# Regrouping of the jobs into expert sets, and placement of each set's expert tiles in the static engine order

A Trainium2 kernel in raw Bass, reviewed for correctness before it was run.

## The reference

~~~python
import numpy as np
import jax
import jax.numpy as jnp
def _softmax(x, axis=-1):
    return jax.nn.softmax(x, axis=axis)
def _gelu(x):
    return jax.nn.gelu(x, approximate=True)
def _silu(x):
    return jax.nn.silu(x)
def _sigmoid(x):
    return jax.nn.sigmoid(x)
def _layernorm(x, axis=-1, eps=1e-05):
    m = jnp.mean(x, axis=axis, keepdims=True)
    v = jnp.var(x, axis=axis, keepdims=True)
    return (x - m) / jnp.sqrt(v + eps)
def _scatter_add(tgt, idx, src, axis=0):
    return tgt.at[idx].add(src)
def _segment_sum(src, seg, n):
    return jax.ops.segment_sum(src, seg, n)
kernel_name = 'mk_macaron_d1_jaxref_r8_e9f776'
def setup_inputs(seed: int=0):
    np.random.seed(seed)
    _w = jnp.asarray
    def _L0_attn_setup():
        import jax, jax.numpy as jnp
        import numpy as np
        DILATION_RATE = 4
        SEGMENT_SIZE = 64
        key = jax.random.key(seed)
        x = jax.random.normal(key, (4, 1024, 128), dtype=jnp.float32)
        return {'x': x}
    _L0_attn_in = _L0_attn_setup()
    def _L0_ffn_setup():
        import jax, jax.numpy as jnp
        import numpy as np
        B, S, D, H, E, K, F = (1, 128, 128, 16, 8, 2, 512)
        def layernorm(x, g, b, eps=1e-05):
            m = x.mean(-1, keepdims=True)
            v = ((x - m) ** 2).mean(-1, keepdims=True)
            return (x - m) * jax.lax.rsqrt(v + eps) * g + b
        key = jax.random.key(seed)
        ks = jax.random.split(key, 8)
        n = lambda k, shape, sc: jax.random.normal(k, shape, dtype=jnp.float32) * sc
        return {'x': n(ks[0], (B, S, D), 1.0), 'w_qkv': n(ks[1], (D, 3 * D), D ** (-0.5)), 'w_o': n(ks[2], (D, D), D ** (-0.5)), 'g1': jnp.ones((D,), jnp.float32), 'b1': jnp.zeros((D,), jnp.float32), 'wg': n(ks[3], (D, E), D ** (-0.5)), 'w1': n(ks[4], (E, D, F), D ** (-0.5)), 'bb1': jnp.zeros((E, F), jnp.float32), 'w2': n(ks[5], (E, F, D), F ** (-0.5)), 'bb2': jnp.zeros((E, D), jnp.float32), 'g2': jnp.ones((D,), jnp.float32), 'b2': jnp.zeros((D,), jnp.float32)}
    _L0_ffn_in = _L0_ffn_setup()
    _d = {'L0_attn_x': _L0_attn_in['x'], 'L0_ffn_w_qkv': _L0_ffn_in['w_qkv'], 'L0_ffn_w_o': _L0_ffn_in['w_o'], 'L0_ffn_g1': _L0_ffn_in['g1'], 'L0_ffn_b1': _L0_ffn_in['b1'], 'L0_ffn_wg': _L0_ffn_in['wg'], 'L0_ffn_w1': _L0_ffn_in['w1'], 'L0_ffn_bb1': _L0_ffn_in['bb1'], 'L0_ffn_w2': _L0_ffn_in['w2'], 'L0_ffn_bb2': _L0_ffn_in['bb2'], 'L0_ffn_g2': _L0_ffn_in['g2'], 'L0_ffn_b2': _L0_ffn_in['b2']}
    _x0 = _d['L0_attn_x']
    _d['L0_attn_x'] = jax.random.normal(jax.random.fold_in(jax.random.key(seed), 1), (16, 256, 128), dtype=_x0.dtype)
    del _x0
    return _d
def reference(L0_attn_x, L0_ffn_w_qkv, L0_ffn_w_o, L0_ffn_g1, L0_ffn_b1, L0_ffn_wg, L0_ffn_w1, L0_ffn_bb1, L0_ffn_w2, L0_ffn_bb2, L0_ffn_g2, L0_ffn_b2):
    def _L0_attn_ref(x):
        import jax, jax.numpy as jnp
        import numpy as np
        DILATION_RATE = 4
        SEGMENT_SIZE = 64
        r, seg = (DILATION_RATE, SEGMENT_SIZE)
        B, S, D = x.shape
        n = S // r
        g = n // seg
        scale = 1.0 / jnp.sqrt(jnp.asarray(D, dtype=x.dtype))
        xs = x.reshape(B, g, seg, r, D)
        scores = jnp.einsum('bgqrd,bgkrd->brgqk', xs, xs) * scale
        probs = jax.nn.softmax(scores, axis=-1)
        out = jnp.einsum('brgqk,bgkrd->bgqrd', probs, xs)
        return out.reshape(B, S, D) / r
    def _L0_ffn_ref(x, w_qkv, w_o, g1, b1, wg, w1, bb1, w2, bb2, g2, b2):
        import jax, jax.numpy as jnp
        import numpy as np
        B, S, D, H, E, K, F = (1, 128, 128, 16, 8, 2, 512)
        def layernorm(x, g, b, eps=1e-05):
            m = x.mean(-1, keepdims=True)
            v = ((x - m) ** 2).mean(-1, keepdims=True)
            return (x - m) * jax.lax.rsqrt(v + eps) * g + b
        b, s, d = x.shape
        hd = d // H
        qkv = x @ w_qkv
        q, k, v = jnp.split(qkv, 3, axis=-1)
        to_heads = lambda t: t.reshape(b, s, H, hd).transpose(0, 2, 1, 3)
        q, k, v = (to_heads(q), to_heads(k), to_heads(v))
        scores = jnp.einsum('bhqd,bhkd->bhqk', q, k) / jnp.sqrt(jnp.float32(hd))
        causal = jnp.tril(jnp.ones((s, s), bool))
        scores = jnp.where(causal, scores, jnp.finfo(scores.dtype).min)
        attn = jax.nn.softmax(scores, axis=-1)
        o = jnp.einsum('bhqk,bhkd->bhqd', attn, v)
        o = o.transpose(0, 2, 1, 3).reshape(b, s, d) @ w_o
        h = layernorm(x + o, g1, b1)
        probs = jax.nn.softmax(h @ wg, axis=-1)
        topv, topi = jax.lax.top_k(probs, K)
        topv = topv / topv.sum(-1, keepdims=True)
        w = (topv[..., None] * jax.nn.one_hot(topi, E, dtype=h.dtype)).sum(-2)
        h1 = jax.nn.gelu(jnp.einsum('bsd,edf->ebsf', h, w1) + bb1[:, None, None, :])
        y = jnp.einsum('ebsf,efd->ebsd', h1, w2) + bb2[:, None, None, :]
        moe = jnp.einsum('ebsd,bse->bsd', y, w)
        return layernorm(h + moe, g2, b2)
    x = L0_attn_x
    x = x + 0.5 * _L0_ffn_ref(_layernorm(x, axis=-1), L0_ffn_w_qkv, L0_ffn_w_o, L0_ffn_g1, L0_ffn_b1, L0_ffn_wg, L0_ffn_w1, L0_ffn_bb1, L0_ffn_w2, L0_ffn_bb2, L0_ffn_g2, L0_ffn_b2)
    x = x + _L0_attn_ref(_layernorm(x, axis=-1))
    x = x + 0.5 * _L0_ffn_ref(_layernorm(x, axis=-1), L0_ffn_w_qkv, L0_ffn_w_o, L0_ffn_g1, L0_ffn_b1, L0_ffn_wg, L0_ffn_w1, L0_ffn_bb1, L0_ffn_w2, L0_ffn_bb2, L0_ffn_g2, L0_ffn_b2)
    return x
_drawn_inputs = setup_inputs
def setup_inputs(seed=0):
    import zlib
    import numpy as np
    out = dict(_drawn_inputs(seed))
    spreads = {'L0_ffn_g1': (1.0, 0.2),
     'L0_ffn_b1': (0.0, 0.1),
     'L0_ffn_bb1': (0.0, 0.303),
     'L0_ffn_bb2': (0.0, 0.1),
     'L0_ffn_g2': (1.0, 0.2),
     'L0_ffn_b2': (0.0, 0.1)}
    factors = {}
    for name, (base, spread) in spreads.items():
        noise = np.random.default_rng([zlib.crc32(name.encode()), seed]).standard_normal(out[name].shape)
        drawn = base * np.exp(spread * noise) if base else spread * noise
        out[name] = jnp.asarray(drawn.astype(out[name].dtype))
    for name, factor in factors.items():
        out[name] = (out[name] * factor).astype(out[name].dtype)
    return out
~~~

## The kernel before

This version passed the check below.

Parts that the change does not touch are left out, as marked.

~~~python
from contextlib import ExitStack
import concourse.bass as bass
from concourse import mybir
ALU = mybir.AluOpType
ACT = mybir.ActivationFunctionType
AX = mybir.AxisListType
F32 = mybir.dt.float32
BF16 = mybir.dt.bfloat16
U32 = mybir.dt.uint32
I32 = mybir.dt.int32
P = 128
SEQS, S, D = 16, 256, 128
HEADS, HD = 16, 8
E, F = 8, 512
RATE = 4
PHASE = S // RATE
CHUNKS = SEQS // 2
TOK = 2 * S
TT = TOK // P
FC = F // P
GROUPS = 4
EPS = 1e-5
MASKED = -1e30
SLOT = 32
BLOCKS = S // SLOT
JOBS = 2 * CHUNKS
SET_SIZES = (2, 2, 2, 2, 2, 2, 2, 2)
SETS = len(SET_SIZES)
FIRST_JOB = tuple(sum(SET_SIZES[:s]) for s in range(SETS + 1))
SET_OF = tuple(s for s in range(SETS) for _ in range(SET_SIZES[s]))
SET_TT = max(SET_SIZES) * TT
BATCH = 3
def set_tiles(s):
    return (2 * SET_SIZES[s] * TT * P + E * (P - 1)) // P
def set_batches(s):
    return -(-set_tiles(s) // BATCH)
FIRST_TILE = tuple(sum(set_tiles(i) for i in range(s)) for s in range(SETS + 1))
FIRST_BATCH = tuple(sum(set_batches(i) for i in range(s)) for s in range(SETS + 1))
TILES = max(set_tiles(s) for s in range(SETS))
TILE_SET = tuple(s for s in range(SETS) for _ in range(set_tiles(s)))
BATCH_SET = tuple(s for s in range(SETS) for _ in range(set_batches(s)))
RING = 4
PROBS = 3
WEIGHTS = 6
KEPT = 6
DEPTH = 3
ACTS = 4
ROW = 2 * F + FC + D
LAST_TILE = FIRST_TILE[SETS - 1]
SPARE = min(10, set_tiles(SETS - 1) - WEIGHTS)
def batch_tiles(s, q):
    return range(BATCH * q, min(BATCH * q + BATCH, set_tiles(s)))
def first_slot(s):
    return SET_TT - SET_SIZES[s] * TT
PLACES = {
    "scores0": -1.927, "scores1": -1.378, "exps0": 0.322, "exps1": 0.83, "weigh0": 1.451, "weigh1": 1.679,
    "scores2": -1.076, "scores3": -0.617, "exps2": 1.342, "exps3": 1.854, "weigh2": 2.082, "weigh3": 2.444,
    "expand": -2.689, "shift": -0.093, "rows0": 2.655, "rows1": 2.849, "norm": -4.189, "norm_apply": -3.923,
    "turn": -3.515, "project1": -3.248, "spread1": -3.541, "project0": -2.856, "spread0": -1.55, "values": -1.895,
    "bias": -1.2, "residual": 1.522, "merge": 5.196, "attn_out": 5.35, "mid_norm": 5.725, "mid_norm_apply": 6.114,
    "turn_mid": 6.856, "route": 7.124, "gate": 7.191, "rank": 11.86, "scatter0": 11.876, "scatter1": 11.917,
    "scatter2": 12.578, "scatter3": 13.235, "load_tiles0": 13.754, "load_tiles": 12.816, "load_weights0": 13.277,
    "load_weights1": 13.29, "load_weights2": 13.802, "turn_tiles0": 14.681, "turn_tiles": 14.346, "first0": 14.982,
    "first1": 15.055, "first2": 15.098, "second0": 15.141, "second1": 15.277, "second2": 15.361,
    "store_tiles": 15.433, "gather0": 22.948, "gather1": 23.074, "gather2": 23.31, "gather3": 23.765,
    "combine": 24.171, "end_norm": 24.584, "end_norm_apply": 24.789, "end_add": 24.937, "store": 27.354,
    "long_norm": 25.066, "long_norm_apply": 25.299, "long_turn": 25.391, "long_scores0": 25.706,
    "long_scores1": 25.871, "long_values0": 26.626, "long_values1": 26.909, "scatter4": 13.9, "scatter5": 14.5,
}
ENGINES = {
    "PE": ("turn", "project", "bias", "values", "scores", "exps", "weigh", "rows", "merge", "attn_out", "turn_mid",
           "route", "rank", "turn_tiles", "first", "second", "long_turn", "long_scores", "long_values"),
    "ACT": ("turn", "project", "bias", "exps", "weigh", "merge", "gate", "turn_tiles", "first", "long_turn", "long_scores"),
    "DVE": ("norm", "norm_apply", "project", "values", "expand", "scores", "shift", "rows", "attn_out",
            "mid_norm", "mid_norm_apply", "turn_mid", "route", "gate", "rank", "second", "combine", "end_norm", "end_norm_apply",
            "end_add", "long_norm", "long_norm_apply", "long_values"),
    "POOL": ("exps", "residual", "norm", "mid_norm", "mid_norm_apply", "scatter", "gather", "end_norm",
             "end_norm_apply", "long_norm"),
    "SP": ("spread", "load_tiles", "load_weights", "store_tiles", "store"),
}
BY_SEQUENCE = ("scores", "exps", "weigh", "expand", "shift", "rows")
BY_SET = ("rank", "scatter", "load_tiles", "turn_tiles", "store_tiles", "first", "second", "load_weights")
def set_of(piece):
    kind, no = piece[0], piece[1] if len(piece) > 1 else 0
    if kind in BY_SET:
        return no
    return SET_OF[no // 2 if kind in BY_SEQUENCE else no + CHUNKS if kind == "store" else no]
def turn_of(piece):
    kind, no = piece[0], piece[1] if len(piece) > 1 else 0
    if kind in BY_SET:
        return 0 if kind == "rank" else piece[2]
    if kind in BY_SEQUENCE:
        return no - 2 * FIRST_JOB[set_of(piece)]
    return (no + CHUNKS if kind == "store" else no) - FIRST_JOB[set_of(piece)]
def stretch_of(s):
    return {0: 0, 1: 1, SETS - 2: 3, SETS - 1: 4}.get(s, 2)
def make_orders():
    found = []
    def put(half, name, *piece):
        found.append((half, name, piece))
    put(0, "bias", "bias")
    for n in range(2 * JOBS):
        for j in range(GROUPS):
            for kind in ("scores", "exps", "weigh"):
                put(2 * n, f"{kind}{j}", kind, n, j)
        put(2 * n, "expand", "expand", n)
        put(2 * n, "shift", "shift", n)
        for qt in range(2):
            put(2 * n, f"rows{qt}", "rows", n, qt)
    for m in range(JOBS):
        for kind in ("norm", "norm_apply", "turn", "values", "residual", "merge", "attn_out", "mid_norm",
                     "mid_norm_apply", "turn_mid", "route", "gate"):
            put(4 * m, kind, kind, m)
        for which in range(2):
            put(4 * m, f"project{which}", "project", m, which)
            put(4 * m, f"spread{which}", "spread", m, which)
    for s in range(SETS):
        at = 4 * FIRST_JOB[s + 1] - 8
        put(at, "rank", "rank", s)
        for t in range(SET_SIZES[s] * TT):
            put(at, f"scatter{t // 2}", "scatter", s, t)
        for q in range(set_batches(s)):
            step = at + q
            put(step, "load_tiles" if q else "load_tiles0", "load_tiles", s, q)
            put(step, "turn_tiles" if q else "turn_tiles0", "turn_tiles", s, q)
            for n, t in enumerate(batch_tiles(s, q)):
                if s == SETS - 1 and WEIGHTS <= t < WEIGHTS + SPARE:
                    put(at + 1 + 0.01 * (t - WEIGHTS + 1), "load_weights2", "load_weights", s, t)
                else:
                    put(step, f"load_weights{n}", "load_weights", s, t)
                for kind in ("first", "second"):
                    put(step, f"{kind}{n}", kind, s, t)
            put(step, "store_tiles", "store_tiles", s, q)
        for m in range(FIRST_JOB[s], FIRST_JOB[s + 1]):
            c = m - FIRST_JOB[s]
            done = at + set_batches(s) - 8
            for tt in range(TT):
                put(done + c, f"gather{tt}", "gather", m, tt)
            for kind in ("combine", "end_norm", "end_norm_apply", "end_add"):
                put(done + c, kind, kind, m)
            if m >= CHUNKS:
                put(done + c, "store", "store", m - CHUNKS)
            else:
                for kind in ("long_norm", "long_norm_apply", "long_turn"):
                    put(done + 2 * c, kind, kind, m)
                for b in range(2):
                    put(done + 2 * c, f"long_scores{b}", "long_scores", m, b)
                    put(done + 2 * c, f"long_values{b}", "long_values", m, b)
    def place(half, name, piece):
        return half + PLACES[name]
    orders = {}
    for engine, kinds in ENGINES.items():
        own = [f for f in found if f[2][0] in kinds]
        orders[engine] = [piece for _, _, piece in sorted(own, key=lambda f: place(*f))]
    return orders
ORDER = make_orders()
IN_RING = ("turn", "project", "bias", "values", "weigh", "rows", "merge", "attn_out", "turn_mid", "route", "rank",
           "turn_tiles", "first", "second", "long_turn", "long_scores", "long_values")
RING_NO = {p: n for n, p in enumerate(p for p in ORDER["PE"] if p[0] in IN_RING)}
QUAD_NO = {p: n for n, p in enumerate(p for p in ORDER["PE"] if p[0] in ("scores", "exps"))}
EXP_NO = {p: n for n, p in enumerate(p for p in ORDER["PE"] if p[0] == "exps")}
EXP_KINDS, GELU_KINDS = ("exps", "gate", "long_scores"), ("first",)
def table_changes():
    used = [p for p in ORDER["ACT"] if p[0] in EXP_KINDS + GELU_KINDS]
    first = [b for a, b in zip(used, used[1:]) if (a[0] in GELU_KINDS) != (b[0] in GELU_KINDS)]
    return {p: (p[0] in GELU_KINDS, no) for no, p in enumerate(first)}
NEW_TABLE = table_changes()
def build(nc, x, w_qkv, w_o, g1, b1, wg, w1, bb1, w2, bb2, g2, b2, out):
    x_phases = x.rearrange("(c q) (n h g) d -> c g n q h d", q=2, h=2, g=2)
    out_phases = out.rearrange("(c q) (n h g) d -> c g n q h d", q=2, h=2, g=2)
    parts = nc.dram_tensor("query_key_parts", [2, 2, P, TOK], F32, kind="Internal").ap()
    packed = nc.dram_tensor("expert_weights", [E * P, ROW], F32, kind="Internal").ap()
    packed_of = packed.rearrange("(e p) n -> e p n", e=E)
    sorted_h = [nc.dram_tensor(f"sorted_rows{i}", [TILES * P, D], F32, kind="Internal").ap() for i in range(DEPTH)]
    sorted_y = [nc.dram_tensor(f"sorted_outputs{i}", [TILES * P, D], F32, kind="Internal").ap() for i in range(DEPTH)]
    with ExitStack() as ctx:
        def sb(name, shape, dt=F32):
            return ctx.enter_context(nc.sbuf_tensor(name, shape, dt))
        def sem(name):
            return ctx.enter_context(nc.semaphore(name))
        def sems(name, n):
            return [sem(f"{name}{i}") for i in range(n)]
        wqkv, wo, wgate = sb("wqkv", [P, 3 * D]), sb("wo", [P, D]), sb("wgate", [P, E])
        bb1_rows, bb1_t = sb("bb1_rows", [E * FC, P]), sb("bb1_t", [P, E * FC])
        g1_row, b1_row = sb("g1_row", [P, D]), sb("b1_row", [P, D])
        g2_row, b2_row = sb("g2_row", [P, D]), sb("b2_row", [P, D])
        g2_half, b2_half = sb("g2_half", [P, D]), sb("b2_half", [P, D])
        ident, causal = sb("ident", [P, P]), sb("causal", [P, P], BF16)
        four_ident, block_mask = sb("four_ident", [P, 4, SLOT], BF16), sb("block_mask", [P, SLOT], BF16)
        head_of = sb("head_of", [P, 4])
        before_bf, ones_bf = sb("before_bf", [P, P], BF16), sb("ones_bf", [P, P], BF16)
        row_of = sb("row_of", [P, SLOT])
        expert_no, steps_of = sb("expert_no", [P, E]), sb("steps_of", [P, SET_TT])
        tile_start, tiles_before = sb("tile_start", [P, TILES]), sb("tiles_before", [P, E, E])
        zeros = sb("zeros", [P, D])
        xs = sb("xs", [P, CHUNKS * TT, D])
        xn = sb("xn", [P, 4, TT, D])
        xn_t = sb("xn_t", [P, TOK])
        qk = sb("qk", [P, 2, 2, TOK])
        q_heads = sb("q_heads", [P, 2, BLOCKS, 4, SLOT])
        q4, k4 = sb("q4", [P, GROUPS, TOK]), sb("k4", [P, 2, GROUPS, TOK])
        q4s = sb("q4s", [P, 2, GROUPS, S])
        values = sb("values", [P, 2, TT, HEADS, SLOT])
        probs = sb("probs", [P, PROBS, 4, 3 * P])
        shift_cols, shift_rows = sb("shift_cols", [P, BLOCKS, SLOT]), sb("shift_rows", [P, S])
        attn_t = sb("attn_t", [P, 2, GROUPS, S])
        denom = sb("denom", [P, 2, HEADS])
        attn, attn_feat = sb("attn", [P, TT, D]), sb("attn_feat", [P, TOK])
        stats, moments = sb("stats", [P, 4, TT, 6]), sb("moments", [P, 4, TT, 2])
        var_eps, rstd, power = sb("var_eps", [P, 4, TT]), sb("rstd", [P, 4, TT]), sb("power", [P, TT])
        h_rows = sb("h_rows", [P, KEPT, TT, D])
        h_t = attn_feat
        logits = sb("logits", [P, TT, E])
        top8, top8_at = sb("top8", [P, TT, 8]), sb("top8_at", [P, TT, 8], U32)
        top_at = sb("top_at", [P, 2, TT])
        gap, gap_exp, gate_den = sb("gap", [P, TT]), sb("gap_exp", [P, TT]), sb("gate_den", [P, TT])
        gates = sb("gates", [P, 8, 2, TT])
        chosen = sb("chosen", [P, 2, 2, SET_TT, E])
        chosen_bf = sb("chosen_bf", [P, 2, SET_TT + 1, E], BF16)
        steps, tiles_e = sb("steps", [P, E, SET_TT]), sb("tiles_e", [P, E])
        bases, base_e = sb("bases", [P, E, E]), sb("base_e", [P, E])
        places, place_of = sb("places", [P, SET_TT, E]), sb("place_of", [P, 2, SET_TT, E])
        place_f, place = sb("place_f", [P, 2, SET_TT]), sb("place", [P, DEPTH, 2 * SET_TT], U32)
        passed, expert_f = sb("passed", [1, TILES, E - 1]), sb("expert_f", [1, TILES])
        expert_at = sb("expert_at", [1, DEPTH, TILES], I32)
        tile_rows = sb("tile_rows", [P, 2, BATCH, D])
        tile_t = sb("tile_t", [P, 2, BATCH, P])
        weights = sb("weights", [P, WEIGHTS, ROW])
        act = sb("act", [P, ACTS, FC, P])
        tile_y = sb("tile_y", [P, 2, BATCH, D])
        picked = sb("picked", [P, 2, 2, TT, D])
        long_xn = sb("long_xn", [P, TT, 132])
        long_xn_t = sb("long_xn_t", [P, TOK])
        long_e = sb("long_e", [P, 2, 2, P])
        long_rec = sb("long_rec", [P, TT])
        one_in, one_out = sb("one_in", [P, 1]), sb("one_out", [P, 1])
        ps_quad = ctx.enter_context(nc.psum_tensor("ps_quad", [P, 4, 512], F32))
        ps_ring = ctx.enter_context(nc.psum_tensor("ps_ring", [P, RING, 512], F32))
        w_in, small_in, x_in = sem("w_in"), sem("small_in"), sems("x_in", CHUNKS)
        const_dve, const_pool = sem("const_dve"), sem("const_pool")
        bias_ready, halved, packed_in = sem("bias_ready"), sem("halved"), sem("packed_in")
        values_cleared = sem("values_cleared")
        zeroed = sem("zeroed")
        ring_full, ring_free = sem("ring_full"), sems("ring_free", RING)
        pair_full, pair_free = sems("pair_full", 2), sems("pair_free", 2)
        dve_done = sem("dve_done")
        xn_ready, mid_ready, h_scaled, h_ready = sem("xn_ready"), sem("mid_ready"), sem("h_scaled"), sem("h_ready")
        parts_out = sems("parts_out", 2)
        parts_in = [sems("queries_in", 2), sems("keys_in", 2)]
        expanded, shift_ready, selected = sem("expanded"), sem("shift_ready"), sem("selected")
        gap_ready, gap_exp_ready = sem("gap_ready"), sem("gap_exp_ready")
        chosen_ready, places_ready = sem("chosen_ready"), sem("places_ready")
        scattered, tiles_in, weights_in = sems("scattered", DEPTH), sems("tiles_in", 2), sems("weights_in", WEIGHTS)
        spare_in = sems("spare_in", SPARE)
        tile_y_ready, tile_y_out = sem("tile_y_ready"), sems("tile_y_out", 2)
        gathered, combined = sems("gathered", 2), sem("combined")
        last_rows_in, last_result = sems("last_rows_in", TT), sem("last_result")
        var_ready, rstd_ready = sems("var_ready", 4), sems("rstd_ready", 4)
        residual_ready, end_normed, end_scaled = sem("residual_ready"), sem("end_normed"), sem("end_scaled")
        result_ready, stored, table_set = sem("result_ready"), sem("stored"), sem("table_set")
        long_ready = sem("long_ready")
        def bank(piece):
            return ps_ring[:, RING_NO[piece] % RING, :]
        def take(pe, piece):
            n = RING_NO[piece]
            if n >= RING:
                pe.wait_ge(ring_free[n % RING], n // RING)
        def full(eng, piece):
            eng.wait_ge(ring_full, RING_NO[piece] + 1)
        def free_sem(piece):
            return ring_free[RING_NO[piece] % RING]
        def freed(eng, piece):
            eng.wait_ge(free_sem(piece), RING_NO[piece] // RING + 1)
        def pair_used(eng, piece, a):
            eng.wait_ge(pair_full[a], QUAD_NO[piece] + 1)
        def pair_emptied(eng, piece, a):
            eng.wait_ge(pair_free[a], QUAD_NO[piece] + 1)
        NORM, MID, END, LONG = range(4)
        def chunk_rows(m):
            return xs[:, TT * (m % CHUNKS):TT * (m % CHUNKS) + TT, :]
        unused = ([k4[:, :, :, :].rearrange("p a j t -> p (a j t)")[:, ROW * i:ROW * i + ROW] for i in range(3)]
                  + [values[:, :, :, :, :].rearrange("p a t h d -> p (a t h d)")[:, ROW * i:ROW * i + ROW]
                     for i in range(3)]
                  + [probs[:, :, :, :].rearrange("p a i n -> p (a i n)")[:, ROW * i:ROW * i + ROW] for i in range(3)]
                  + [q4[:, :, :].rearrange("p j t -> p (j t)")[:, 0:ROW]])
        def spare_no(k):
            return k - LAST_TILE - WEIGHTS if 0 <= k - LAST_TILE - WEIGHTS < SPARE else None
        def ring_no(k):
            return k if k < LAST_TILE + WEIGHTS else k - SPARE
        def slot_user(k):
            if spare_no(k) is not None or k < WEIGHTS:
                return None
            before = ring_no(k) - WEIGHTS
            return before if before < LAST_TILE + WEIGHTS else before + SPARE
        def weights_of(k):
            return weights[:, ring_no(k) % WEIGHTS, :] if spare_no(k) is None else unused[spare_no(k)]
        def weights_landed(k):
            if spare_no(k) is None:
                return weights_in[ring_no(k) % WEIGHTS], 16 * (ring_no(k) // WEIGHTS + 1)
            return spare_in[spare_no(k)], 16
        def tile_no(s, t):
            return FIRST_TILE[s] + t
        def batch_no(s, q):
            return FIRST_BATCH[s] + q
        def tile_of(k):
            return TILE_SET[k], k - FIRST_TILE[TILE_SET[k]]
        def batch_of(n):
            return BATCH_SET[n], n - FIRST_BATCH[BATCH_SET[n]]
        def batches_stored(s, par):
            return 16 * ((FIRST_BATCH[s + 1] + 1 - par) // 2)
        def rows_scattered(s):
            return sum(2 * 16 * TT * SET_SIZES[i] for i in range(s % DEPTH, s + 1, DEPTH))
        SMALL = 7
        PACKED = 3 + E
        CONSTANTS_POOL = 4
        CONSTANTS_DVE = 4
        block = ctx.enter_context(nc.Block())
        @block.sync
        def _(sp):
            def load_chunk(c):
                for g in range(2):
                    for q in range(2):
                        sp.dma_start(xs[PHASE * g:PHASE * g + PHASE, TT * c + 2 * q:TT * c + 2 * q + 2, :],
                                     x_phases[c, g][:, q, :, :]).then_inc(x_in[c], 16)
            load_chunk(0)
            sp.dma_start(wqkv[:, :], w_qkv).then_inc(w_in, 16)
            load_chunk(1)
            sp.dma_start(wo[:, :], w_o).then_inc(small_in, 16)
            sp.dma_start(wgate[:, :], wg).then_inc(small_in, 16)
            sp.dma_start(bb1_rows[:, :], bb1.rearrange("e (c p) -> (e c) p", p=P)).then_inc(small_in, 16)
            for row, given in ((g1_row, g1), (b1_row, b1), (g2_row, g2), (b2_row, b2)):
                sp.dma_start(row[:, :], given.rearrange("(a n) -> a n", a=1).broadcast_to([P, D])
                             ).then_inc(small_in, 16)
            def load_rows():
                for c in range(2, CHUNKS):
                    load_chunk(c)
# ... lines 337 to 350 left out
            def spread(m, which):
                rows = parts[m % 2, which]
                into = k4[:, m % 2, :, :] if which else q4
                freed(sp, ("project", m, which))
                sp.dma_start(rows, qk[:, m % 2, which, :]).then_inc(parts_out[which], 16)
# ... lines 356 to 367 left out
            def load_tiles(s, q):
# ... lines 369 to 374 left out
                sp.dma_start(tile_rows[:, n % 2, 0:k, :],
                             sorted_h[s % DEPTH][BATCH * q * P:(BATCH * q + k) * P, :].rearrange("(t p) d -> p t d", p=P)
                             ).then_inc(tiles_in[n % 2], 16)
            def load_weights(s, t):
                k = tile_no(s, t)
                if t == 0:
# ... lines 381 to 401 left out
            def store(c):
# ... lines 403 to 408 left out
                for q in range(2):
                    store_sequence(c, q)
            pieces = {"spread": spread, "load_tiles": load_tiles, "load_weights": load_weights,
                      "store_tiles": store_tiles, "store": store}
            for kind, *at in ORDER["SP"]:
# ... lines 414 to 629 left out
        def _(sc):
# ... lines 631 to 712 left out
            def change_table(piece):
                if piece in NEW_TABLE:
# ... lines 715 to 717 left out
                    if gelu:
                        sc.activation(one_out[:, :], one_in[:, :], ACT.Gelu_apprx_tanh).then_inc(table_set, 1)
                    else:
                        sc.activation(one_out[:, :], one_in[:, :], ACT.Exp).then_inc(table_set, 1)
            pieces = {"turn": turn, "project": project, "bias": bias, "exps": exps, "weigh": weigh, "merge": merge, "gate": gate,
# ... lines 723 to 728 left out
        def _(dve):
# ... lines 730 to 752 left out
            def norm(m):
                rows = chunk_rows(m)
                if m < CHUNKS:
                    dve.wait_ge(x_in[m], 64)
                else:
                    freed(dve, ("long_values", m - CHUNKS, 1))
                statistics(NORM, lambda tt: rows[:, tt, :])
# ... lines 760 to 792 left out
            def scores(n, i):
                late, soon = BLOCKS - 1 - i, i
                split = SLOT * (late + 1)
                for a in range(2):
                    groups = slice(2 * a, 2 * a + 2)
                    pair_used(dve, ("scores", n, i), a)
                    dve.tensor_reduce(shift_cols[:, late, groups], ps_quad[:, groups, 0:split], AX.X, ALU.max)
                    dve.tensor_reduce(shift_cols[:, soon, groups], ps_quad[:, groups, split:9 * SLOT], AX.X, ALU.max
                                      ).then_inc(pair_free[a], 1)
            def shift(n):
# ... lines 803 to 839 left out
            def route(m):
# ... lines 841 to 845 left out
                for tt in range(TT):
                    ins = dve.max(top8[:, tt, :], logits[:, tt, :])
                step(ins)
                settle()
# ... lines 850 to 1067 left out
        def _(pool):
# ... lines 1069 to 1118 left out
            def gather(m, tt):
                s = SET_OF[m]
                slot = first_slot(s) + (m - FIRST_JOB[s]) * TT + tt
                if tt == 0:
                    for par in range(2):
                        pool.wait_ge(tile_y_out[par], batches_stored(s, par))
                    if m >= 2:
                        pool.wait_ge(result_ready, m - 1)
                landed = last_rows_in[tt] if m == JOBS - 1 else gathered[m % 2]
                for n in range(2):
                    pool.indirect_dma_start(
# ... lines 1130 to 1175 left out
_INS = ['L0_attn_x', 'L0_ffn_w_qkv', 'L0_ffn_w_o', 'L0_ffn_g1', 'L0_ffn_b1', 'L0_ffn_wg', 'L0_ffn_w1',
        'L0_ffn_bb1', 'L0_ffn_w2', 'L0_ffn_bb2', 'L0_ffn_g2', 'L0_ffn_b2']
def kernel(**inputs):
# ... lines 1179 to 1184 left out
    for name in _INS:
        a = _np.ascontiguousarray(inputs[name])
        arrays[f"in_{name}"] = a
        args.append(nc.dram_tensor(f"in_{name}", a.shape, _mybir.dt.from_np(a.dtype), kind="ExternalInput").ap())
    out = nc.dram_tensor("out_rows", [SEQS, S, D], _mybir.dt.float32, kind="ExternalOutput").ap()
# ... lines 1190 to 1193 left out
~~~

## The change

The sixteen jobs were routed to the experts in eight sets of two. The new grouping uses nine sets, with one job in the first and the last, so that expert work can start after the first job and less of it remains after the last. Because a short set follows a longer one more closely than the longer one's batches take, a running `tiles_at` starts each set's tiles after the previous set's batches. Gathers, final normalisation and the long attention are placed from the same value.

~~~diff
--- before.py
+++ after.py
@@ -23,9 +23,9 @@
 MASKED = -1e30
 SLOT = 32
 BLOCKS = S // SLOT
 JOBS = 2 * CHUNKS
-SET_SIZES = (2, 2, 2, 2, 2, 2, 2, 2)
+SET_SIZES = (1, 2, 2, 2, 2, 2, 2, 2, 1)
 SETS = len(SET_SIZES)
 FIRST_JOB = tuple(sum(SET_SIZES[:s]) for s in range(SETS + 1))
 SET_OF = tuple(s for s in range(SETS) for _ in range(SET_SIZES[s]))
 SET_TT = max(SET_SIZES) * TT
@@ -115,26 +115,27 @@
             put(4 * m, f"project{which}", "project", m, which)
             put(4 * m, f"spread{which}", "spread", m, which)
     for s in range(SETS):
         at = 4 * FIRST_JOB[s + 1] - 8
+        tiles_at = max(at, tiles_at + set_batches(s - 1)) if s else at
         put(at, "rank", "rank", s)
         for t in range(SET_SIZES[s] * TT):
             put(at, f"scatter{t // 2}", "scatter", s, t)
         for q in range(set_batches(s)):
-            step = at + q
+            step = tiles_at + q
             put(step, "load_tiles" if q else "load_tiles0", "load_tiles", s, q)
             put(step, "turn_tiles" if q else "turn_tiles0", "turn_tiles", s, q)
             for n, t in enumerate(batch_tiles(s, q)):
                 if s == SETS - 1 and WEIGHTS <= t < WEIGHTS + SPARE:
-                    put(at + 1 + 0.01 * (t - WEIGHTS + 1), "load_weights2", "load_weights", s, t)
+                    put(tiles_at + 1 + 0.01 * (t - WEIGHTS + 1), "load_weights2", "load_weights", s, t)
                 else:
                     put(step, f"load_weights{n}", "load_weights", s, t)
                 for kind in ("first", "second"):
                     put(step, f"{kind}{n}", kind, s, t)
             put(step, "store_tiles", "store_tiles", s, q)
         for m in range(FIRST_JOB[s], FIRST_JOB[s + 1]):
             c = m - FIRST_JOB[s]
-            done = at + set_batches(s) - 8
+            done = tiles_at + set_batches(s) - 8
             for tt in range(TT):
                 put(done + c, f"gather{tt}", "gather", m, tt)
             for kind in ("combine", "end_norm", "end_norm_apply", "end_add"):
                 put(done + c, kind, kind, m)
~~~

## The check

The check is the build for the chip, then a run in the instruction-level simulator with its race detector on. The run must end, and the outputs must be finite and agree with the reference within bounds. The ways it can end:

A. it passes
B. a data race: two accesses to the same memory (SBUF, PSUM or DRAM) that nothing orders, a PSUM bank conflict among them
C. a semaphore race: a wait that different increments can meet, or an increment or clear that is not ordered with a wait and can change what the wait sees
D. deadlock or hang: instructions wait on each other for ever, whether the build finds the cycle, the simulator stops, or the run times out
E. NaN or inf turns up in an output or on the way
F. wrong values: finite, but they differ from the reference by more than the check allows
G. a read of memory that was never written or still holds another tile's data, or an access out of bounds
H. the build refuses the kernel: no space, an operand or instruction that the hardware rules do not allow, or a check of the builder such as low-precision accumulation
I. the chip stops the program with an error

## The review, before the run

**Sizes.** The new `SET_SIZES` still sums to 16, and `FIRST_JOB` is 0,1,3,5,7,9,11,13,15,16. A one-job set has (1024+1016)//128 = 15 tiles in 5 batches; a two-job set has 23 tiles in 8. `SET_TT` stays 8 and `TILES` stays 23, so every SBUF and DRAM shape is unchanged. Expert tiles rise from 184 to 191.

**Order of sets.** `at` is -4, 4, 12, …, 52, 56. `tiles_at` equals `at` except for the last set, where max(56, 52+8) = 60. Set 7's final `load_weights` sits at 72.29 and set 8's first at 73.277. Set 7's final `turn_tiles` is at 73.346 and set 8's first at 74.681. Global batch and tile order is therefore kept, which `batch_no`, `tile_no` and the modulo buffers need.

**Weight ring.** `load_weights` t=0..5 of set 8 reuse the slots of set 7's tiles 17..22. Those tiles' `second` pieces are at 72.361, 73.141, 73.277, 73.361, 74.141 and 74.277. The loads are at 73.277, 73.29, 73.802, 74.277, 74.29 and 74.802. Each load is later than its user.

**Spare weights.** `SPARE` becomes min(10, 9) = 9 and `LAST_TILE` 176. Spare tiles are 182..190, all in the last set, and `make_orders` and `spare_no` agree. `unused` has ten entries, so nine fit. The loads move from about 70.8 to 74.8, after job 15's attention (`weigh3` at 64.4), so k4, values and probs are idle.

**Tile buffers.** `tile_rows` for set 8, q=1 loads at 73.816, after set 7's last `turn_tiles` at 73.346. `tile_t`, `act` and `tile_y` follow global numbers with the same spacing.

**Stores and gathers.** A set's last `store_tiles` is at tiles_at+batches+14.433 and its first gather at +14.948, for either size. `batches_stored` counts by `FIRST_BATCH`, so five batches in set 0 only shift parity. `result_ready, m - 1` guards `picked`: gather(15) is at 79.948 and end_add(13) at 76.937.

**Three-deep buffers.** rank(8) is at 67.86. Set 5's last gather is at 60.77 and its combine at 61.17. Sets 6 and 7, still live, use other indices modulo 3. `rows_scattered` sums actual sizes.

**Mixed set 4 (jobs 7 and 8).** The long attention, the store branch and `chunk_rows` are chosen per job. norm(8+j) is at 27.811+4j. long_values(j,1) is at 19.909 for j=0, 4j+26.909 for odd j and 4j+24.909 for other even j, always earlier. `long_xn` reuse keeps at least two steps between jobs.

**Kept rows and gates.** For the first job of a two-job set, end_add(m-6) is at 4m+0.937 and residual(m) at 4m+1.522, as before. The eight gate slots have wide margins.

**Deadlock.** Pieces sort on the same place in every engine, and job pieces have period four, so moving set starts by four keeps the interleave. One existing inversion, `spread1` (-3.541) before `project1` (-3.248), has no SP piece of a set between the two. Ring numbers and table changes are recomputed from the order.

**Numerics.** Per-expert count is at most 512 in a short set, below the 1024 that eight steps cover. Job arithmetic is otherwise the same.

**Least trusted place.** The omitted body of `rank` and the initial zeroing deserve least trust. With `first_slot` = 4, set 0 never writes slots 0..3 of `chosen` or `chosen_bf`, and set 8 finds stale ones there. Any pass over all eight slots would read unwritten or old counts. Zeroing sized by the first sets rather than by `TILES` would leave rows that set 3 loads. Visible evidence is favourable: `first_slot` is used in `gather`, the helpers use per-set sizes, and places exist for size-three sets.

A 0.79, B 0.04, C 0.02, D 0.05, E 0.01, F 0.04, G 0.04, H 0.01, I 0.00

Forecast: A

## The result

The version passed the check.

## An earlier try

An earlier version of this change deadlocked:

~~~text
DeadlockException: Deadlock detected!
simulate(): machine quiescent with 5 timeline(s) still parked — deadlock:
  core 0 I-11870: parked on SemWait { wait: SyncWait { sync_type: semaphore, id: 148, ant_name: Some("tiles_in1"), wait_mode: sem_ge_imm, wait_value: Some(496), wait_reg: None }, receive_overhead_ns: 12 }
  core 0 I-14814: parked on SemWait { wait: SyncWait { sync_type: semaphore, id: 117, ant_name: Some("ring_full"), wait_mode: sem_ge_imm, wait_value: Some(792), wait_reg: None }, receive_overhead_ns: 4 }
  core 0 I-18928: parked on SemWait { wait: SyncWait { sync_type: semaphore, id: 166, ant_name: Some("tile_y_out1"), wait_mode: sem_ge_imm, wait_value: Some(448), wait_reg: None }, receive_overhead_ns: 11 }
  core 0 I-20693: parked on SemWait { wait: SyncWait { sync_type: semaphore, id: 165, ant_name: Some("tile_y_out0"), wait_mode: sem_ge_imm, wait_value: Some(496), wait_reg: None }, receive_overhead_ns: 8 }
  core 0 I-3107: parked on SemWait { wait: SyncWait { sync_type: semaphore, id: 119, ant_name: Some("ring_free1"), wait_mode: sem_ge_imm, wait_value: Some(197), wait_reg: None }, receive_overhead_ns: 0 }
  Core 0: SP waits for ACT, ACT waits for PE, PE waits for SP.
[cut]
~~~

From that version to this one:

~~~diff
--- before.py
+++ after.py
@@ -110,36 +110,37 @@
     for m in range(JOBS):
         for kind in ("norm", "norm_apply", "turn", "values", "residual", "merge", "attn_out", "mid_norm",
                      "mid_norm_apply", "turn_mid", "route", "gate"):
             put(4 * m, kind, kind, m)
         for which in range(2):
             put(4 * m, f"project{which}", "project", m, which)
             put(4 * m, f"spread{which}", "spread", m, which)
     for s in range(SETS):
         at = 4 * FIRST_JOB[s + 1] - 8
+        tiles_at = max(at, tiles_at + set_batches(s - 1)) if s else at
         put(at, "rank", "rank", s)
         for t in range(SET_SIZES[s] * TT):
             put(at, f"scatter{t // 2}", "scatter", s, t)
         for q in range(set_batches(s)):
-            step = at + q
+            step = tiles_at + q
             put(step, "load_tiles" if q else "load_tiles0", "load_tiles", s, q)
             put(step, "turn_tiles" if q else "turn_tiles0", "turn_tiles", s, q)
             for n, t in enumerate(batch_tiles(s, q)):
                 if s == SETS - 1 and WEIGHTS <= t < WEIGHTS + SPARE:
-                    put(at + 1 + 0.01 * (t - WEIGHTS + 1), "load_weights2", "load_weights", s, t)
+                    put(tiles_at + 1 + 0.01 * (t - WEIGHTS + 1), "load_weights2", "load_weights", s, t)
                 else:
                     put(step, f"load_weights{n}", "load_weights", s, t)
                 for kind in ("first", "second"):
                     put(step, f"{kind}{n}", kind, s, t)
             put(step, "store_tiles", "store_tiles", s, q)
         for m in range(FIRST_JOB[s], FIRST_JOB[s + 1]):
             c = m - FIRST_JOB[s]
-            done = at + set_batches(s) - 8
+            done = tiles_at + set_batches(s) - 8
             for tt in range(TT):
                 put(done + c, f"gather{tt}", "gather", m, tt)
             for kind in ("combine", "end_norm", "end_norm_apply", "end_add"):
                 put(done + c, kind, kind, m)
             if m >= CHUNKS:
                 put(done + c, "store", "store", m - CHUNKS)
             else:
                 for kind in ("long_norm", "long_norm_apply", "long_turn"):
                     put(done + 2 * c, kind, kind, m)
~~~

## Which parts matter

Each of these was run through the same check:

- the change without its part at lines 27 to 27 (from `SET_SIZES = (2, 2, 2, 2, 2, 2, 2, 2)`) of the kernel before: passed the check
- the change without its part at lines 123 to 123 (from `step = at + q`) of the kernel before: deadlocked ("DeadlockException: Deadlock detected! / simulate(): machine quiescent with 5 timeline(s) still parked — deadlock: /   core 0 I-11870: parked on SemWait { wait: SyncWait { sync_type: semaphore, id: 148, ant_name: Some("tiles_in1"), wait_mode: sem_ge_imm, wait_value: Some(496), wait_reg: None }, receive_overhead_ns: 12 }")

## Why

**Global tile order.** `tile_rows[:, n % 2, ...]`, `tile_t`, `tile_y` and the six weight slots are addressed by `batch_no` and `tile_no`, which run on across sets. Every engine must therefore visit batches and tiles in global order. `tiles_at = max(at, tiles_at + set_batches(s - 1)) if s else at` supplies that order. Only the last set is moved by it: `at` is 56, set 7 ends at 52 + 8, so set 8 starts at 60.

**What happens without it.** The earlier try deadlocked with set 8 at step 56. Set 7 covers steps 52 to 59, so the two sets interleave. The wait values fit this count:

- SP reaches `load_weights(8,0)` at 56 + 13.277 = 69.277, before `load_tiles(8,0)` at 69.754. Tile 176 takes the slot of tile 170, which is `second(7,17)`. PE orders that piece at 57 + 15.361 = 72.361.
- The order holds 818 ring pieces, and `second(7,17)` is number 785. Bank 785 % 4 = 1 and 785 // 4 + 1 = 197 give the printed `ring_free1` wait.
- PE reaches `turn_tiles(8,0)` at 70.681, before `second(7,17)`. Batch 61 is the 31st odd batch, so it needs `tiles_in1` at 31 × 16 = 496. Its load, at 69.754, is behind the parked SP piece; `store_tiles(7,2)` at 69.433 is among the pieces between.
- ACT's `ring_full` value 792 is piece 791, `first(7,20)`. That is the last reader of batch 59's `tile_t` half, which batch 61 would overwrite.
- Pool's `tile_y_out0` value 496 is `batches_stored(7, 0)`, a gather of set 7.

So SP holds the load that PE needs, and waits for a PE piece that lies behind PE's own wait. The tool closes the loop through ACT: "SP waits for ACT, ACT waits for PE, PE waits for SP". Assigning the printed waits to engines is inferred from the semaphores and the block order; the wait lines in `load_weights` and `turn_tiles` are not printed.

**This version.** `load_weights(8,0)` moves to 73.277, after `second(7,17)` at 72.361. `turn_tiles(8,0)` moves to 74.681, after set 7's last at 73.346. The other five reused weight slots also load later than their users.

**Which part carries it.** Putting back `step = at + q` alone deadlocked, with the same first parked wait. With the old `SET_SIZES` the new formula passed: sets are 8 apart and have 8 batches, so `tiles_at` equals `at`. The change in sizes creates the need and `step` meets it.

**Gathers.** `done` uses `tiles_at`, so the first gather falls at `tiles_at` + batches + 14.948, after the last store at + 14.433. Left on `at`, set 8's `combine` would sit at 77.171 on DVE, before its last `second` at 79.361. DVE would then wait for a gather that waits for a store of output DVE has not produced. This slip was not run.

**Spare weights.** `SPARE` falls to 9, and `make_orders` and `spare_no` both read it. The destinations were last needed by job 15's attention. Leaving these loads at `at + 1` was not run.

**Slots of a short set.** `first_slot` is 4 for one-job sets, so set 0's one job appears to use slots 4 to 7. The lines that write the slots, and how `rank` treats slots 0 to 3, are not printed. In the passing run no read of unwritten memory was caught and no output left the bounds for these inputs; it does not show by which line.

## On a chip

The deadlock turns on the order of pieces in each engine and on semaphore counts rather than on speed, so that part should carry over; this rests on the code. The DMA page of the Trainium skill warns that two DMAs in flight on one semaphore can satisfy a wait early, and the lines that would show whether two loads can be in flight on one `tiles_in` semaphore are left out.

## The review in hindsight

The forecast was right. The deciding step was "Global batch and tile order is therefore kept, which `batch_no`, `tile_no` and the modulo buffers need", backed by the weight-slot table that compares each load with the `second` it must follow. The deadlocked runs broke exactly that ordering, and the first row of the table, 73.277 against 72.361, becomes 69.277 against 72.361 without `tiles_at`.

The doubts about stale slots in `rank` and about initial zeroing were left open because the bodies are not printed. The passing run found nothing there.

One real gap is that the review checked the new placements without working out what the old `at + q` would have done. The review noted that `tiles_at` equals `at` for the other eight sets, but the comparison would also have shown that without that line the last set's pieces interleave with set 7's and deadlock.

## What to carry to other kernels

In a statically ordered kernel whose buffers are indexed by a running number, check that every engine's order visits those numbers monotonically whenever group sizes change. Compare the start of each group with the start plus length of the one before it: equal sizes can hide the requirement, as they did here with 8 steps and 8 batches. For each reused slot, put the reload and the last use of the old contents on one scale, and check that no engine meets a wait for the reload before it has done that last use.
